# A change to a kernel

A Trainium2 kernel in raw Bass for eight cores. Each change is traced through the code before it is run; then its result is given, and at the end why.

## The inputs

From the reference program:

~~~python
kernel_name = 'mk_dlrm_tower_d1_rec_r8_507c0c'
~~~

The reference program's inputs, by name, type and shape, before any split over the cores:

~~~text
r_dense_x: float32 [2048, 128]
ids: int32 [2048, 26]
tbl_0: float32 [1000, 128]
tbl_1: float32 [1250, 128]
tbl_2: float32 [125000, 128]
tbl_3: float32 [1250, 128]
tbl_4: float32 [1000, 128]
tbl_5: float32 [1250, 128]
tbl_6: float32 [12500, 128]
tbl_7: float32 [1250, 128]
tbl_8: float32 [12500, 128]
tbl_9: float32 [12500, 128]
tbl_10: float32 [12500, 128]
tbl_11: float32 [12500, 128]
tbl_12: float32 [1000, 128]
tbl_13: float32 [1250, 128]
tbl_14: float32 [12500, 128]
tbl_15: float32 [1250, 128]
tbl_16: float32 [1250, 128]
tbl_17: float32 [1000, 128]
tbl_18: float32 [1000, 128]
tbl_19: float32 [12500, 128]
tbl_20: float32 [12500, 128]
tbl_21: float32 [1000, 128]
tbl_22: float32 [1250, 128]
tbl_23: float32 [1250, 128]
tbl_24: float32 [1250, 128]
tbl_25: float32 [1000, 128]
W_top1: float32 [479, 512]
b_top1: float32 [512]
W_top2: float32 [512, 256]
b_top2: float32 [256]
W_top3: float32 [256, 1]
~~~

## The kernel

This version passes the check below.

~~~python
from contextlib import ExitStack
import concourse.bass as bass
from concourse import mybir
F32 = mybir.dt.float32
F32R = mybir.dt.float32r
F16 = mybir.dt.float16
I32 = mybir.dt.int32
ALU = mybir.AluOpType
ACT = mybir.ActivationFunctionType
P = 128
NCORES = 8
NTILE = 2
BLK = NTILE * P
H1, H2 = 512, 256
NH1, NH2 = H1 // P, H2 // P
ROWS = (1000, 1250, 125000, 1250, 1000, 1250, 12500, 1250, 12500, 12500, 12500, 12500, 1000,
        1250, 12500, 1250, 1250, 1000, 1000, 12500, 12500, 1000, 1250, 1250, 1250, 1000)
NF = len(ROWS)
NHOT = 4
HOT = sorted(range(NF), key=lambda f: (ROWS[f], f))[:NHOT]
COLD = [f for f in range(NF) if f not in HOT]
NCOLD = len(COLD)
ORDER = [NF] + COLD + HOT
NEMB = 1 + NCOLD
PITCH = 32
NCH = [-(-ROWS[f] // P) for f in HOT]
CH0 = [sum(NCH[:t]) for t in range(NHOT + 1)]
PAIR = 2
NPAIR_HOT = NHOT // PAIR
assert NHOT % PAIR == 0
NSPLIT = 2
SPLIT_CH = max(NCH)
NPLACE = NPAIR_HOT
PER_BANK = 4
NGROUP = -(-NEMB // PER_BANK)
QUAD = 32
NQ = P // QUAD
SLOT = 64
PER_ZBANK = 512 // SLOT
NZBANK = QUAD // PER_ZBANK
NPART = 2
PART = QUAD // NPART
DOTS = NF
assert 2 * DOTS <= SLOT
NDIRECT = 4
FIRST_DIRECT = NF + 1 - NQ * NDIRECT
NREST = FIRST_DIRECT - 1
assert NREST * NREST <= P
REST, DENSE = NDIRECT, NDIRECT + 1
NSTEP = NDIRECT + 2
REST_FROM = 2
NPAIR = NF * (NF + 1) // 2
def direct_feature(j, k):
    return FIRST_DIRECT + NDIRECT * j + k
EARLY = [("O", 0), ("T", 0, 0), ("O", 1), ("T", 0, 1), ("O", 2), ("T", 0, 2), ("O", 3),
         ("T", 0, 3), ("T", 0, 4), ("T", 0, 5)]
LATE = [("T", 1, g) for g in range(NGROUP)]
FILLS = EARLY + LATE
NEARLY = len(EARLY)
FILL_OF = [FILLS.index(("O", t)) for t in range(NHOT)]
ONES_ROW, SIGN_ROW = NHOT, 32
SPREAD_ROWS = SIGN_ROW + NHOT
assert ONES_ROW < SIGN_ROW
def members(g):
    return range(PER_BANK * g, min(PER_BANK * (g + 1), NEMB))
def cold_members(g):
    return sum(m > 0 for m in members(g))
def pair_tables(j):
    return range(PAIR * j, PAIR * (j + 1))
def hot_runs(j):
    runs, at = [], 0
    for c in range(max(NCH[t] for t in pair_tables(j))):
        ts = [t for t in pair_tables(j) if c < NCH[t]]
        runs.append((c, ts, at))
        at += len(ts)
    return runs
def cols(s):
    return slice(P * s, P * (s + 1))
def last_fill(s):
    return max(n for n, f in enumerate(FILLS) if f[0] == "O" or f[1] == s) + 1
def build(nc, d, cold_tables, hot_tables, out):
    with ExitStack() as ctx:
        def sb(name, shape, dt=F32):
            return ctx.enter_context(nc.sbuf_tensor(name, shape, dt))
        def psum(name):
            return ctx.enter_context(nc.psum_tensor(name, [P, 512], F32))
        def sem(name):
            return ctx.enter_context(nc.semaphore(name))
        ids_lim = sb("ids_lim", [P, NTILE + 2, NCOLD], I32)
        ids_neg = sb("ids_neg", [P, NTILE, NCOLD], I32)
        ids_ok = sb("ids_ok", [P, NTILE, NCOLD], I32)
        hot_lim = sb("hot_lim", [NHOT, BLK + 2], I32)
        hot_ids = sb("hot_ids", [SPREAD_ROWS, BLK], F16)
        spread = sb("spread", [SPREAD_ROWS, NHOT, P], F16)
        behind = sb("behind", [P, NHOT, BLK], F16)
        emb = [sb(f"emb{s}", [P, NEMB, P]) for s in range(NTILE)]
        embT = sb("embT", [P, BLK, PITCH])
        raw = sb("raw", [P, CH0[NHOT], P])
        tab_hi = [sb(f"tab_hi{k}", [P, SPLIT_CH, P], F32R) for k in range(NSPLIT)]
        tab_lo = [sb(f"tab_lo{k}", [P, SPLIT_CH, P], F32R) for k in range(NSPLIT)]
        hot = [sb(f"hot{k}", [P, BLK * max(sum(NCH[t] for t in pair_tables(j)) for j in range(k, NPAIR_HOT, NPLACE))],
                  F32R) for k in range(NPLACE)]
        z = sb("z", [P, NSTEP, BLK])
        rest = sb("rest", [NREST, NREST, P])
        w1_sb = sb("w1_sb", [P, NSTEP, H1])
        w2_sb = sb("w2_sb", [P, NH1, H2])
        w3_sb = sb("w3_sb", [P, NH2])
        b1_sb = sb("b1_sb", [P, NH1])
        b2_sb = sb("b2_sb", [P, NH2])
        ident_sb = sb("ident_sb", [P, P])
        h1 = sb("h1", [P, NH1, BLK])
        h2 = sb("h2", [P, NH2, BLK])
        y = sb("y", [1, BLK])
        tp = [psum(f"tp{k}") for k in range(2)]
        hp = [psum(f"hp{k}") for k in range(2)]
        dots = ctx.enter_context(nc.psum_tensor("dots", [P, QUAD, SLOT], F32))
        zp = [dots[:, PER_ZBANK * k:PER_ZBANK * (k + 1), :].rearrange("p i g -> p (i g)") for k in range(NZBANK)]
        spread_bank = zp + [hp[1]]
        assert NPAIR_HOT <= len(spread_bank)
        def fill_bank(n):
            return (tp + hp)[n % 4] if n < NEARLY else tp[n % 2]
        def layer_bank(s, m):
            return hp[m % 2] if s == 0 else (hp + tp)[m]
        def dot_slots(i0, n):
            return dots[:, i0:i0 + n, 0:2 * DOTS].rearrange("p i (e g) -> p i e g", g=DOTS)
        ids_in = sem("ids_in")
        hot_in = sem("hot_in")
        spread_in = sem("spread_in")
        ident_in = sem("ident_in")
        w1_in = sem("w1_in")
        w2_in = sem("w2_in")
        dense_in = [sem(f"dense_in{s}") for s in range(NTILE)]
        dense_t_in = sem("dense_t_in")
        table_in = [sem(f"table_in{t}") for t in range(NHOT)]
        pad_zero = sem("pad_zero")
        hot_cleared = sem("hot_cleared")
        clamped = sem("clamped")
        hot_clamped = sem("hot_clamped")
        ids_spread = sem("ids_spread")
        behind_ready = sem("behind_ready")
        table_hi = sem("table_hi")
        table_lo = sem("table_lo")
        hot_made = sem("hot_made")
        gathered = [[sem(f"gathered{s}_{g}") for g in range(NGROUP)] for s in range(NTILE)]
        filled = sem("filled")
        emptied = sem("emptied")
        interacted = [sem(f"interacted{s}") for s in range(NTILE)]
        dots_by_vector = [sem(f"dots_by_vector{s}") for s in range(NTILE)]
        dots_by_scalar = [sem(f"dots_by_scalar{s}") for s in range(NTILE)]
        rest_by_vector = [sem(f"rest_by_vector{s}") for s in range(NTILE)]
        rest_by_scalar = [sem(f"rest_by_scalar{s}") for s in range(NTILE)]
        rest_in = [sem(f"rest_in{s}") for s in range(NTILE)]
        h1_full = [sem(f"h1_full{s}") for s in range(NTILE)]
        h1_ready = [sem(f"h1_ready{s}") for s in range(NTILE)]
        h2_full = [sem(f"h2_full{s}") for s in range(NTILE)]
        h2_ready = [sem(f"h2_ready{s}") for s in range(NTILE)]
        y_full = [sem(f"y_full{s}") for s in range(NTILE)]
        y_ready = sem("y_ready")
        stored = sem("stored")
        def hot_chunk(t, c):
            j = t // PAIR
            at = next(at + ts.index(t) for chunk, ts, at in hot_runs(j) if chunk == c)
            return hot[j % NPLACE][:, BLK * at:BLK * (at + 1)]
        def raw_of(t):
            return raw[:, CH0[t]:CH0[t] + NCH[t], :]
        block = ctx.enter_context(nc.Block())
        @block.sync
        def _(sp):
            def load_table(t):
                sp.dma_start(raw_of(t), hot_tables[t].rearrange("(p c) d -> p c d", c=NCH[t])).then_inc(table_in[t], 16)
            def load_dense(s):
                sp.dma_start(emb[s][:, 0, :], d["dense"][cols(s), :]).then_inc(dense_in[s], 16)
            sp.dma_start(ids_lim[:], d["ids_cold"]).then_inc(ids_in, 16)
            sp.dma_start(spread[:], d["spreading"]).then_inc(spread_in, 16)
            load_table(0)
            sp.dma_start(ident_sb[:], d["ident"]).then_inc(ident_in, 16)
            load_table(1)
            load_dense(0)
            for t in range(2, NHOT):
                load_table(t)
            load_dense(1)
            sp.dma_start(w1_sb[:], d["w1"]).then_inc(w1_in, 16)
            sp.dma_start(b1_sb[:], d["b1"]).then_inc(w1_in, 16)
            sp.dma_start(z[:, DENSE, :], d["dense_t"]).then_inc(dense_t_in, 16)
            sp.dma_start(w2_sb[:], d["w2"]).then_inc(w2_in, 16)
            sp.dma_start(b2_sb[:], d["b2"]).then_inc(w2_in, 16)
            sp.dma_start(w3_sb[:], d["w3"]).then_inc(w2_in, 16)
            for s in range(NTILE):
                sp.wait_ge(rest_by_vector[s], NPART)
                sp.wait_ge(rest_by_scalar[s], NPART)
                sp.dma_start(z[0:NREST * NREST, REST, cols(s)], rest[:]).then_inc(rest_in[s], 16)
            sp.wait_ge(y_ready, NTILE)
            sp.dma_start(out, y[:]).then_inc(stored, 16)
            sp.wait_ge(stored, 16)
        @block.gpsimd
        def _(pool):
            nc.gpsimd.memset(embT[:, :, NF + 1:PITCH], 0.0).then_inc(pad_zero, 1)
            pool.wait_ge(clamped, 3)
            for s in range(NTILE):
                for n in range(NCOLD):
                    nc.gpsimd.indirect_dma_start(
                        emb[s][:, 1 + n, :], None, cold_tables[n],
                        bass.IndirectOffsetOnAxis(ids_ok[:, s, n:n + 1], 0),
                    ).then_inc(gathered[s][(1 + n) // PER_BANK], 16)
        def place(copy, s, part, quadrants, rest_done, direct_done):
            for c in quadrants:
                row = QUAD * c + PART * part
                last = copy(rest[:, :, row:row + PART],
                            dot_slots(PART * part, PART)[QUAD * c:QUAD * c + NREST, :, c % 2, 0:NREST
                                                         ].rearrange("a i b -> a b i"))
            last.then_inc(rest_done, 1)
            for c in quadrants:
                row = P * s + QUAD * c + PART * part
                for j in range(NQ):
                    b = direct_feature(j, 0) - 1
                    last = copy(z[QUAD * j:QUAD * (j + 1), 0:NDIRECT, row:row + PART],
                                dot_slots(PART * part, PART)[QUAD * c:QUAD * (c + 1), :, c % 2, b:b + NDIRECT
                                                             ].rearrange("a i b -> a b i"))
            last.then_inc(direct_done, 1)
        @block.scalar
        def _(act):
            act.dma_start(hot_lim[:], d["ids_hot"]).then_inc(hot_in, 16)
            def keep_behind(j):
                act.wait_ge(ids_spread, j + 1)
                nc.scalar.copy(behind[:, PAIR * j:PAIR * (j + 1), :],
                               spread_bank[j][:].rearrange("p (t b) -> p t b", b=BLK)).then_inc(behind_ready, 1)
            def make_high(t):
                act.wait_ge(table_in[t], 16)
                if t >= NSPLIT:
                    act.wait_ge(filled, FILL_OF[t - NSPLIT] + 1)
                nc.scalar.copy(tab_hi[t % NSPLIT][:, 0:NCH[t], :], raw_of(t)).then_inc(table_hi, 1)
            def empty(n):
                act.wait_ge(filled, n + 1)
                bank = fill_bank(n)
                if FILLS[n][0] == "O":
                    nc.scalar.copy(embT[:, :, NEMB + FILLS[n][1]], bank[:, 0:BLK]).then_inc(emptied, 1)
                else:
                    _, s, g = FILLS[n]
                    m = members(g)
                    nc.scalar.copy(embT[:, cols(s), m[0]:m[-1] + 1].rearrange("d b f -> d f b"),
                                   bank[:, 0:P * len(m)].rearrange("d (f b) -> d f b", b=P)).then_inc(emptied, 1)
            def place_dots(s):
                if s > 0:
                    act.wait_ge(rest_in[s - 1], 16)
                for part in range(NPART):
                    act.wait_ge(interacted[s], part + 1)
                    place(nc.scalar.copy, s, part, (2, 3), rest_by_scalar[s], dots_by_scalar[s])
            def relu_first(s, m):
                act.wait_ge(h1_full[s], m + 1)
                nc.scalar.activation(h1[:, m, cols(s)], layer_bank(s, m)[:, 0:P], ACT.Relu, bias=b1_sb[:, m:m + 1]
                                     ).then_inc(h1_ready[s], 1)
            def relu_second(s):
                for n in range(NH2):
                    act.wait_ge(h2_full[s], n + 1)
                    nc.scalar.activation(h2[:, n, cols(s)], zp[n][:, 0:P], ACT.Relu, bias=b2_sb[:, n:n + 1]
                                         ).then_inc(h2_ready[s], 1)
            def output(s):
                act.wait_ge(y_full[s], 1)
                nc.scalar.copy(y[:, cols(s)], zp[2][0:1, 0:P]).then_inc(y_ready, 1)
            for j in range(NPAIR_HOT):
                keep_behind(j)
            rounded = 0
            for n in range(NEARLY):
                while rounded < min(NHOT, NSPLIT) and FILL_OF[rounded] - 1 <= n:
                    make_high(rounded)
                    rounded += 1
                empty(n)
                if rounded >= NSPLIT and rounded < NHOT and n >= FILL_OF[rounded - NSPLIT]:
                    make_high(rounded)
                    rounded += 1
            place_dots(0)
            act.wait_ge(w1_in, 32)
            empty(NEARLY)
            for m in range(NH1):
                relu_first(0, m)
            act.wait_ge(w2_in, 48)
            relu_second(0)
            empty(NEARLY + 1)
            output(0)
            for n in range(NEARLY + 2, len(FILLS)):
                empty(n)
            place_dots(1)
            for m in range(NH1):
                relu_first(1, m)
            relu_second(1)
            output(1)
        @block.vector
        def _(dve):
            nc.vector.memset(hot_ids[:], 1.0).then_inc(hot_cleared, 1)
            dve.wait_ge(ids_in, 16)
            ids_raw = ids_lim[:, 0:NTILE, :]
            rows, top = (ids_lim[:, NTILE + k:NTILE + k + 1, :].broadcast_to([P, NTILE, NCOLD]) for k in range(2))
            nc.vector.scalar_tensor_tensor(out=ids_neg[:], in0=ids_raw, scalar=0, in1=rows,
                                           op0=ALU.is_lt, op1=ALU.mult).then_inc(clamped, 1)
            dve.wait_ge(clamped, 1)
            nc.vector.tensor_tensor(ids_neg[:], ids_raw, ids_neg[:], ALU.add).then_inc(clamped, 1)
            dve.wait_ge(clamped, 2)
            nc.vector.scalar_tensor_tensor(out=ids_ok[:], in0=ids_neg[:], scalar=0, in1=top,
                                           op0=ALU.max, op1=ALU.min).then_inc(clamped, 1)
            dve.wait_ge(hot_in, 16)
            dve.wait_ge(hot_cleared, 1)
            hot_raw, hot_least, hot_top = hot_lim[:, 0:BLK], hot_lim[:, BLK:BLK + 1], hot_lim[:, BLK + 1:BLK + 2]
            nc.vector.tensor_scalar(hot_ids[0:NHOT, :], hot_raw, hot_least, hot_top, ALU.max, ALU.min)
            nc.vector.tensor_scalar(hot_ids[SIGN_ROW:SPREAD_ROWS, :], hot_raw, 0, None, ALU.is_lt
                                    ).then_inc(hot_clamped, 1)
            def make_hot(j):
                dve.wait_ge(behind_ready, j + 1)
                for c, ts, at in hot_runs(j):
                    last = nc.vector.tensor_scalar(
                        hot[j % NPLACE][:, BLK * at:BLK * (at + len(ts))].rearrange("p (t b) -> p t b", b=BLK),
                        behind[:, ts[0]:ts[-1] + 1, :], float(c), None, ALU.is_equal)
                last.then_inc(hot_made, 1)
            def make_low(t):
                dve.wait_ge(table_hi, t + 1)
                if t >= NSPLIT:
                    dve.wait_ge(filled, FILL_OF[t - NSPLIT] + 1)
                half = NCH[t] // 2
                for c in (slice(0, half), slice(half, NCH[t])):
                    last = nc.vector.tensor_tensor(tab_lo[t % NSPLIT][:, c, :], raw_of(t)[:, c, :],
                                                   tab_hi[t % NSPLIT][:, c, :].bitcast(F32), ALU.subtract)
                last.then_inc(table_lo, 1)
            for j in range(NPAIR_HOT):
                make_hot(j)
                for t in pair_tables(j):
                    make_low(t)
            for s in range(NTILE):
                if s > 0:
                    dve.wait_ge(rest_in[s - 1], 16)
                for part in range(NPART):
                    dve.wait_ge(interacted[s], part + 1)
                    place(nc.vector.tensor_copy, s, part, (0, 1), rest_by_vector[s], dots_by_vector[s])
        @block.tensor
        def _(pe):
            pe.wait_ge(spread_in, 16)
            pe.wait_ge(hot_clamped, 1)
            for t in range(NHOT):
                j, k = divmod(t, PAIR)
                last = nc.tensor.matmul(spread_bank[j][:, BLK * k:BLK * (k + 1)], spread[:, t, :], hot_ids[:],
                                        start=True, stop=True)
                if k == PAIR - 1:
                    last.then_inc(ids_spread, 1)
            def fill(n):
                bank = fill_bank(n)
                if FILLS[n][0] == "O":
                    t = FILLS[n][1]
                    pe.wait_ge(hot_made, t // PAIR + 1)
                    pe.wait_ge(table_lo, t + 1)
                else:
                    _, s, g = FILLS[n]
                    pe.wait_ge(gathered[s][g], 16 * cold_members(g))
                    if g == 0:
                        pe.wait_ge(dense_in[s], 16)
                before = [e for e in range(n) if fill_bank(e) is bank]
                if before:
                    pe.wait_ge(emptied, before[-1] + 1)
                if FILLS[n][0] == "O":
                    for c in range(NCH[t]):
                        nc.tensor.matmul(bank[:, 0:BLK], tab_hi[t % NSPLIT][:, c, :], hot_chunk(t, c),
                                         start=(c == 0), stop=False)
                        last = nc.tensor.matmul(bank[:, 0:BLK], tab_lo[t % NSPLIT][:, c, :], hot_chunk(t, c),
                                                start=False, stop=(c == NCH[t] - 1))
                else:
                    for k, m in enumerate(members(g)):
                        last = nc.tensor.transpose(bank[:, P * k:P * (k + 1)], emb[s][:, m, :], ident_sb[:])
                last.then_inc(filled, 1)
            def interact(s):
                pe.wait_ge(emptied, last_fill(s))
                for i in range(QUAD):
                    for h in range(2):
                        b = P * s + 2 * QUAD * h + 2 * i
                        last = nc.tensor.matmul(
                            dot_slots(i, 1)[2 * QUAD * h:2 * QUAD * (h + 1), 0, :, :],
                            embT[:, b:b + 2, :].rearrange("d e f -> d (e f)"), embT[:, b:b + 2, 1:NF + 1],
                            start=True, stop=True)
                    if i % PART == PART - 1:
                        last.then_inc(interacted[s], 1)
            def layer_part(s, m, k):
                rows = NREST * NREST if k == REST else P
                return nc.tensor.matmul(layer_bank(s, m)[:, 0:P], w1_sb[0:rows, k, P * m:P * (m + 1)],
                                        z[0:rows, k, cols(s)], start=(k == DENSE), stop=(k == REST))
            def first_layer(s, m):
                for k in range(NDIRECT):
                    layer_part(s, m, k)
            def second_layer(s):
                for m in range(NH1):
                    pe.wait_ge(h1_ready[s], m + 1)
                    for n in range(NH2):
                        last = nc.tensor.matmul(zp[n][:, 0:P], w2_sb[:, m, P * n:P * (n + 1)], h1[:, m, cols(s)],
                                                start=(m == 0), stop=(m == NH1 - 1))
                        if m == NH1 - 1:
                            last.then_inc(h2_full[s], 1)
            def output(s):
                pe.wait_ge(h2_ready[s], NH2)
                for n in range(NH2):
                    last = nc.tensor.matmul(zp[2][0:1, 0:P], w3_sb[:, n:n + 1], h2[:, n, cols(s)],
                                            start=(n == 0), stop=(n == NH2 - 1))
                last.then_inc(y_full[s], 1)
            pe.wait_ge(ident_in, 16)
            for n in range(NEARLY):
                if n == 3:
                    pe.wait_ge(behind_ready, NPAIR_HOT)
                fill(n)
            pe.wait_ge(pad_zero, 1)
            interact(0)
            fill(NEARLY)
            pe.wait_ge(w1_in, 32)
            pe.wait_ge(dense_t_in, 16)
            pe.wait_ge(dots_by_vector[0], NPART)
            pe.wait_ge(dots_by_scalar[0], NPART)
            for m in range(NH1):
                if m >= 2:
                    pe.wait_ge(h1_ready[0], m - 1)
                layer_part(0, m, DENSE)
                first_layer(0, m)
                if m == 0:
                    pe.wait_ge(rest_in[0], 16)
                layer_part(0, m, REST).then_inc(h1_full[0], 1)
            pe.wait_ge(w2_in, 48)
            second_layer(0)
            fill(NEARLY + 1)
            output(0)
            for n in range(NEARLY + 2, len(FILLS)):
                fill(n)
            pe.wait_ge(y_ready, 1)
            interact(1)
            for m in range(NH1):
                layer_part(1, m, DENSE)
            pe.wait_ge(dots_by_vector[1], NPART)
            pe.wait_ge(dots_by_scalar[1], NPART)
            for m in range(NH1):
                first_layer(1, m)
                if m < REST_FROM:
                    continue
                if m == REST_FROM:
                    pe.wait_ge(rest_in[1], 16)
                for done in range(0 if m == REST_FROM else m, m + 1):
                    layer_part(1, done, REST).then_inc(h1_full[1], 1)
            second_layer(1)
            output(1)
def pair_row(f, g):
    return f * (2 * NF + 1 - f) // 2 + g - f - 1
def kernel(**inputs):
    import numpy as np
    import concourse.bacc as bacc
    from concourse.bass_utils import run_bass_kernel_spmd
    ids = np.asarray(inputs["ids"])
    dense = np.asarray(inputs["r_dense_x"])
    batch = ids.shape[0]
    assert batch == NCORES * BLK
    w1 = np.asarray(inputs["W_top1"])
    w1_laid = np.zeros((NSTEP, P, H1), w1.dtype)
    for j in range(NQ):
        for k in range(NDIRECT):
            b = direct_feature(j, k)
            for a in range(b):
                w1_laid[k, QUAD * j + a] = w1[pair_row(*sorted((ORDER[a], ORDER[b])))]
    for b in range(1, NREST + 1):
        for a in range(b):
            w1_laid[REST, NREST * a + b - 1] = w1[pair_row(*sorted((ORDER[a], ORDER[b])))]
    w1_laid[DENSE] = w1[NPAIR:]
    spread = np.zeros((SPREAD_ROWS, NHOT, P), np.float16)
    for t in range(NHOT):
        spread[t, t] = 1
        spread[ONES_ROW, t] = -NCH[t] * np.arange(P)
        spread[SIGN_ROW + t, t] = ROWS[HOT[t]]
    limit = np.broadcast_to(np.array([[ROWS[f] for f in COLD], [ROWS[f] - 1 for f in COLD]], np.int32), (P, 2, NCOLD))
    hot_limit = np.array([[-ROWS[f], ROWS[f] - 1] for f in HOT], np.int32)
    same = {
        "w1": np.ascontiguousarray(w1_laid.transpose(1, 0, 2)),
        "b1": np.ascontiguousarray(np.asarray(inputs["b_top1"]).reshape(NH1, P).T),
        "w2": np.ascontiguousarray(np.asarray(inputs["W_top2"]).reshape(NH1, P, H2).transpose(1, 0, 2)),
        "b2": np.ascontiguousarray(np.asarray(inputs["b_top2"]).reshape(NH2, P).T),
        "w3": np.ascontiguousarray(np.asarray(inputs["W_top3"]).reshape(NH2, P).T),
        "ident": np.eye(P, dtype=np.float32),
        "spreading": spread,
    }
    for f in COLD:
        same[f"tbl_{f}"] = np.ascontiguousarray(inputs[f"tbl_{f}"])
    for t, f in enumerate(HOT):
        padded = np.zeros((P * NCH[t], P), np.float32)
        padded[:ROWS[f]] = inputs[f"tbl_{f}"]
        same[f"tbl_{f}"] = padded
    in_maps = []
    for core in range(NCORES):
        mine = slice(BLK * core, BLK * (core + 1))
        cold = ids[mine][:, COLD].reshape(NTILE, P, NCOLD).transpose(1, 0, 2)
        in_maps.append({
            "ids_cold": np.ascontiguousarray(np.concatenate([cold, limit], axis=1)),
            "ids_hot": np.ascontiguousarray(np.concatenate([ids[mine][:, HOT].T, hot_limit], axis=1)),
            "dense": np.ascontiguousarray(dense[mine]),
            "dense_t": np.ascontiguousarray(dense[mine].reshape(NTILE, 2, QUAD, 2, P).transpose(4, 0, 1, 3, 2)
                                            .reshape(P, BLK)),
            **same,
        })
    nc = bacc.Bacc("TRN2", target_bir_lowering=False, num_devices=NCORES)
    d = {name: nc.dram_tensor(name, a.shape, mybir.dt.from_np(a.dtype), kind="ExternalInput").ap()
         for name, a in in_maps[0].items()}
    out = nc.dram_tensor("out", (1, BLK), F32, kind="ExternalOutput").ap()
    build(nc, d, [d[f"tbl_{f}"] for f in COLD], [d[f"tbl_{f}"] for f in HOT], out)
    r = run_bass_kernel_spmd(nc, in_maps, core_ids=list(range(NCORES)))
    outs = [r.results[core]["out"].reshape(NTILE, 2, 2, QUAD).transpose(0, 1, 3, 2) for core in range(NCORES)]
    return np.concatenate([o.reshape(BLK, 1) for o in outs], axis=0)
~~~

## The check

Each version is built for the chip and then run in the instruction-level simulator with its race detector on. The run must end, and the outputs must be finite and agree with the reference within bounds. A version can fail by a data race, a semaphore race, a deadlock, NaN or inf, wrong values, a read of memory that it has not written, or a refusal by the build. The simulator fills memory that was never written with NaN and refuses most reads of bytes that still belong to an earlier tile. The race detector takes semaphore waits and drains, with what follows from them, as order. Queue order serves between TensorE's matmuls and transposes, except in the row-tile case below; on another engine it does not order a compute instruction's write after an earlier compute instruction's read, whatever the distance. It also counts as data races, when nothing orders them, two engines on one PSUM bank and 32-partition quadrant, reads included; two matmuls from different row tiles of one tiling mode into one bank and quadrant; and two Pool instructions in which different Q7 cores both read or both write the same 16 partitions, the cores being counted from each operand's start partition. A wait on an engine's compute instruction covers its earlier compute instructions. Most reads of SBUF or PSUM bytes last written under another tensor's name are refused, padding included.

## Change 1, to the kernel above

~~~diff
--- before.py
+++ after.py
@@ -16,23 +16,25 @@
 ROWS = (1000, 1250, 125000, 1250, 1000, 1250, 12500, 1250, 12500, 12500, 12500, 12500, 1000,
         1250, 12500, 1250, 1250, 1000, 1000, 12500, 12500, 1000, 1250, 1250, 1250, 1000)
 NF = len(ROWS)
-NHOT = 4
+NHOT = 10
 HOT = sorted(range(NF), key=lambda f: (ROWS[f], f))[:NHOT]
 COLD = [f for f in range(NF) if f not in HOT]
 NCOLD = len(COLD)
 ORDER = [NF] + COLD + HOT
-NEMB = 1 + NCOLD
 PITCH = 32
 NCH = [-(-ROWS[f] // P) for f in HOT]
 CH0 = [sum(NCH[:t]) for t in range(NHOT + 1)]
+LOADS = [[0], [1], [2, 3, 4], [5, 6, 7], [8, 9]]
+LOAD_OF = {t: n for n, ts in enumerate(LOADS) for t in ts}
 PAIR = 2
 NPAIR_HOT = NHOT // PAIR
 assert NHOT % PAIR == 0
-NSPLIT = 2
+NSPLIT = 3
 SPLIT_CH = max(NCH)
-NPLACE = NPAIR_HOT
+NPLACE = 2
 PER_BANK = 4
-NGROUP = -(-NEMB // PER_BANK)
+NGROUP = NCOLD // PER_BANK
+assert NCOLD % PER_BANK == 0
 QUAD = 32
 NQ = P // QUAD
 SLOT = 64
@@ -48,13 +50,12 @@
 assert NREST * NREST <= P
 REST, DENSE = NDIRECT, NDIRECT + 1
 NSTEP = NDIRECT + 2
-REST_FROM = 2
 NPAIR = NF * (NF + 1) // 2
 def direct_feature(j, k):
     return FIRST_DIRECT + NDIRECT * j + k
-EARLY = [("O", 0), ("T", 0, 0), ("O", 1), ("T", 0, 1), ("O", 2), ("T", 0, 2), ("O", 3),
-         ("T", 0, 3), ("T", 0, 4), ("T", 0, 5)]
-LATE = [("T", 1, g) for g in range(NGROUP)]
+EARLY = [("O", 0), ("O", 1), ("T", 0, 0), ("O", 2), ("T", 0, 1), ("O", 3), ("T", 0, 2), ("O", 4), ("O", 5),
+         ("T", 0, 3), ("O", 6), ("T", 1, 0), ("O", 7), ("T", 1, 1), ("O", 8), ("O", 9)]
+LATE = [("T", 1, 2), ("T", 1, 3)]
 FILLS = EARLY + LATE
 NEARLY = len(EARLY)
 FILL_OF = [FILLS.index(("O", t)) for t in range(NHOT)]
@@ -62,9 +63,7 @@
 SPREAD_ROWS = SIGN_ROW + NHOT
 assert ONES_ROW < SIGN_ROW
 def members(g):
-    return range(PER_BANK * g, min(PER_BANK * (g + 1), NEMB))
-def cold_members(g):
-    return sum(m > 0 for m in members(g))
+    return range(PER_BANK * g, PER_BANK * (g + 1))
 def pair_tables(j):
     return range(PAIR * j, PAIR * (j + 1))
 def hot_runs(j):
@@ -76,9 +75,18 @@
     return runs
 def cols(s):
     return slice(P * s, P * (s + 1))
+def laid_out(**widths):
+    at, parts = 0, {}
+    for name, width in widths.items():
+        parts[name] = slice(at, at + width)
+        at += width
+    return parts, at
+EARLY_PARTS, EARLY_WIDTH = laid_out(ident=P, dense_t=BLK)
+WEIGHT_PARTS, WEIGHT_WIDTH = laid_out(w1=NSTEP * H1 - H1, w2=NH1 * H2, w3=NH2, b1=NH1, b2=NH2, w1_dense=H1)
+SPREAD_PARTS, SPREAD_WIDTH = laid_out(ids=BLK + 2, weights=NHOT * P // 2)
 def last_fill(s):
     return max(n for n, f in enumerate(FILLS) if f[0] == "O" or f[1] == s) + 1
-def build(nc, d, cold_tables, hot_tables, out):
+def build(nc, d, cold_tables, out):
     with ExitStack() as ctx:
         def sb(name, shape, dt=F32):
             return ctx.enter_context(nc.sbuf_tensor(name, shape, dt))
@@ -89,25 +97,27 @@
         ids_lim = sb("ids_lim", [P, NTILE + 2, NCOLD], I32)
         ids_neg = sb("ids_neg", [P, NTILE, NCOLD], I32)
         ids_ok = sb("ids_ok", [P, NTILE, NCOLD], I32)
-        hot_lim = sb("hot_lim", [NHOT, BLK + 2], I32)
+        hot_load = sb("hot_load_sb", [SPREAD_ROWS, SPREAD_WIDTH], I32)
+        hot_lim = hot_load[0:NHOT, SPREAD_PARTS["ids"]]
+        spread = hot_load[:, SPREAD_PARTS["weights"]].bitcast(F16).rearrange("r (t p) -> r t p", p=P)
         hot_ids = sb("hot_ids", [SPREAD_ROWS, BLK], F16)
-        spread = sb("spread", [SPREAD_ROWS, NHOT, P], F16)
         behind = sb("behind", [P, NHOT, BLK], F16)
-        emb = [sb(f"emb{s}", [P, NEMB, P]) for s in range(NTILE)]
+        emb = [sb(f"emb{s}", [P, NCOLD, P]) for s in range(NTILE)]
         embT = sb("embT", [P, BLK, PITCH])
         raw = sb("raw", [P, CH0[NHOT], P])
         tab_hi = [sb(f"tab_hi{k}", [P, SPLIT_CH, P], F32R) for k in range(NSPLIT)]
         tab_lo = [sb(f"tab_lo{k}", [P, SPLIT_CH, P], F32R) for k in range(NSPLIT)]
         hot = [sb(f"hot{k}", [P, BLK * max(sum(NCH[t] for t in pair_tables(j)) for j in range(k, NPAIR_HOT, NPLACE))],
                   F32R) for k in range(NPLACE)]
-        z = sb("z", [P, NSTEP, BLK])
-        rest = sb("rest", [NREST, NREST, P])
-        w1_sb = sb("w1_sb", [P, NSTEP, H1])
-        w2_sb = sb("w2_sb", [P, NH1, H2])
-        w3_sb = sb("w3_sb", [P, NH2])
-        b1_sb = sb("b1_sb", [P, NH1])
-        b2_sb = sb("b2_sb", [P, NH2])
-        ident_sb = sb("ident_sb", [P, P])
+        rest = [emb[s][0:NREST, 0:NREST, :] for s in range(NTILE)]
+        early_sb = sb("early_sb", [P, EARLY_WIDTH])
+        ident_sb, dense_t = (early_sb[:, EARLY_PARTS[name]] for name in ("ident", "dense_t"))
+        z = sb("z", [P, DENSE, BLK])
+        weights_sb = sb("weights_sb", [P, WEIGHT_WIDTH])
+        w1_sb, w2_sb, w3_sb, b1_sb, b2_sb, w1_dense = (weights_sb[:, WEIGHT_PARTS[name]] for name in
+                                                       ("w1", "w2", "w3", "b1", "b2", "w1_dense"))
+        w1_sb = w1_sb.rearrange("p (k h) -> p k h", h=H1)
+        w2_sb = w2_sb.rearrange("p (m h) -> p m h", h=H2)
         h1 = sb("h1", [P, NH1, BLK])
         h2 = sb("h2", [P, NH2, BLK])
         y = sb("y", [1, BLK])
@@ -120,18 +130,19 @@
         def fill_bank(n):
             return (tp + hp)[n % 4] if n < NEARLY else tp[n % 2]
         def layer_bank(s, m):
-            return hp[m % 2] if s == 0 else (hp + tp)[m]
+            return ((hp + tp)[m] if s == 0 else zp[m])[:, 0:P]
+        def second_bank(s, n):
+            return (hp, tp)[s][n][:, 0:P]
+        def out_bank(s):
+            return (hp, tp)[s][0][0:1, 0:P]
         def dot_slots(i0, n):
             return dots[:, i0:i0 + n, 0:2 * DOTS].rearrange("p i (e g) -> p i e g", g=DOTS)
         ids_in = sem("ids_in")
         hot_in = sem("hot_in")
-        spread_in = sem("spread_in")
-        ident_in = sem("ident_in")
-        w1_in = sem("w1_in")
-        w2_in = sem("w2_in")
-        dense_in = [sem(f"dense_in{s}") for s in range(NTILE)]
-        dense_t_in = sem("dense_t_in")
-        table_in = [sem(f"table_in{t}") for t in range(NHOT)]
+        early_in = sem("early_in")
+        weights_in = sem("weights_in")
+        tables_in = [sem(f"tables_in{n}") for n in range(len(LOADS))]
+        dense_put = sem("dense_put")
         pad_zero = sem("pad_zero")
         hot_cleared = sem("hot_cleared")
         clamped = sem("clamped")
@@ -162,33 +173,24 @@
             at = next(at + ts.index(t) for chunk, ts, at in hot_runs(j) if chunk == c)
             return hot[j % NPLACE][:, BLK * at:BLK * (at + 1)]
         def raw_of(t):
-            return raw[:, CH0[t]:CH0[t] + NCH[t], :]
+            return raw[:, CH0[t]:CH0[t + 1], :]
         block = ctx.enter_context(nc.Block())
         @block.sync
         def _(sp):
-            def load_table(t):
-                sp.dma_start(raw_of(t), hot_tables[t].rearrange("(p c) d -> p c d", c=NCH[t])).then_inc(table_in[t], 16)
-            def load_dense(s):
-                sp.dma_start(emb[s][:, 0, :], d["dense"][cols(s), :]).then_inc(dense_in[s], 16)
+            def load_tables(n):
+                chunks = slice(CH0[LOADS[n][0]], CH0[LOADS[n][-1] + 1])
+                sp.dma_start(raw[:, chunks, :], d["hot_tables"][:, chunks, :]).then_inc(tables_in[n], 16)
             sp.dma_start(ids_lim[:], d["ids_cold"]).then_inc(ids_in, 16)
-            sp.dma_start(spread[:], d["spreading"]).then_inc(spread_in, 16)
-            load_table(0)
-            sp.dma_start(ident_sb[:], d["ident"]).then_inc(ident_in, 16)
-            load_table(1)
-            load_dense(0)
-            for t in range(2, NHOT):
-                load_table(t)
-            load_dense(1)
-            sp.dma_start(w1_sb[:], d["w1"]).then_inc(w1_in, 16)
-            sp.dma_start(b1_sb[:], d["b1"]).then_inc(w1_in, 16)
-            sp.dma_start(z[:, DENSE, :], d["dense_t"]).then_inc(dense_t_in, 16)
-            sp.dma_start(w2_sb[:], d["w2"]).then_inc(w2_in, 16)
-            sp.dma_start(b2_sb[:], d["b2"]).then_inc(w2_in, 16)
-            sp.dma_start(w3_sb[:], d["w3"]).then_inc(w2_in, 16)
+            load_tables(0)
+            load_tables(1)
+            sp.dma_start(early_sb[:], d["early"]).then_inc(early_in, 16)
+            for n in range(2, len(LOADS)):
+                load_tables(n)
+            sp.dma_start(weights_sb[:], d["weights"]).then_inc(weights_in, 16)
             for s in range(NTILE):
                 sp.wait_ge(rest_by_vector[s], NPART)
                 sp.wait_ge(rest_by_scalar[s], NPART)
-                sp.dma_start(z[0:NREST * NREST, REST, cols(s)], rest[:]).then_inc(rest_in[s], 16)
+                sp.dma_start(z[0:NREST * NREST, REST, cols(s)], rest[s]).then_inc(rest_in[s], 16)
             sp.wait_ge(y_ready, NTILE)
             sp.dma_start(out, y[:]).then_inc(stored, 16)
             sp.wait_ge(stored, 16)
@@ -199,13 +201,13 @@
             for s in range(NTILE):
                 for n in range(NCOLD):
                     nc.gpsimd.indirect_dma_start(
-                        emb[s][:, 1 + n, :], None, cold_tables[n],
+                        emb[s][:, n, :], None, cold_tables[n],
                         bass.IndirectOffsetOnAxis(ids_ok[:, s, n:n + 1], 0),
-                    ).then_inc(gathered[s][(1 + n) // PER_BANK], 16)
+                    ).then_inc(gathered[s][n // PER_BANK], 16)
         def place(copy, s, part, quadrants, rest_done, direct_done):
             for c in quadrants:
                 row = QUAD * c + PART * part
-                last = copy(rest[:, :, row:row + PART],
+                last = copy(rest[s][:, :, row:row + PART],
                             dot_slots(PART * part, PART)[QUAD * c:QUAD * c + NREST, :, c % 2, 0:NREST
                                                          ].rearrange("a i b -> a b i"))
             last.then_inc(rest_done, 1)
@@ -219,13 +221,13 @@
             last.then_inc(direct_done, 1)
         @block.scalar
         def _(act):
-            act.dma_start(hot_lim[:], d["ids_hot"]).then_inc(hot_in, 16)
+            act.dma_start(hot_load[:], d["hot_load"]).then_inc(hot_in, 16)
             def keep_behind(j):
                 act.wait_ge(ids_spread, j + 1)
                 nc.scalar.copy(behind[:, PAIR * j:PAIR * (j + 1), :],
                                spread_bank[j][:].rearrange("p (t b) -> p t b", b=BLK)).then_inc(behind_ready, 1)
             def make_high(t):
-                act.wait_ge(table_in[t], 16)
+                act.wait_ge(tables_in[LOAD_OF[t]], 16)
                 if t >= NSPLIT:
                     act.wait_ge(filled, FILL_OF[t - NSPLIT] + 1)
                 nc.scalar.copy(tab_hi[t % NSPLIT][:, 0:NCH[t], :], raw_of(t)).then_inc(table_hi, 1)
@@ -233,30 +235,27 @@
                 act.wait_ge(filled, n + 1)
                 bank = fill_bank(n)
                 if FILLS[n][0] == "O":
-                    nc.scalar.copy(embT[:, :, NEMB + FILLS[n][1]], bank[:, 0:BLK]).then_inc(emptied, 1)
+                    nc.scalar.copy(embT[:, :, 1 + NCOLD + FILLS[n][1]], bank[:, 0:BLK]).then_inc(emptied, 1)
                 else:
                     _, s, g = FILLS[n]
                     m = members(g)
-                    nc.scalar.copy(embT[:, cols(s), m[0]:m[-1] + 1].rearrange("d b f -> d f b"),
+                    nc.scalar.copy(embT[:, cols(s), 1 + m[0]:2 + m[-1]].rearrange("d b f -> d f b"),
                                    bank[:, 0:P * len(m)].rearrange("d (f b) -> d f b", b=P)).then_inc(emptied, 1)
-            def place_dots(s):
-                if s > 0:
-                    act.wait_ge(rest_in[s - 1], 16)
-                for part in range(NPART):
-                    act.wait_ge(interacted[s], part + 1)
-                    place(nc.scalar.copy, s, part, (2, 3), rest_by_scalar[s], dots_by_scalar[s])
+            def place_dots(s, part):
+                act.wait_ge(interacted[s], part + 1)
+                place(nc.scalar.copy, s, part, (2, 3), rest_by_scalar[s], dots_by_scalar[s])
             def relu_first(s, m):
                 act.wait_ge(h1_full[s], m + 1)
-                nc.scalar.activation(h1[:, m, cols(s)], layer_bank(s, m)[:, 0:P], ACT.Relu, bias=b1_sb[:, m:m + 1]
+                nc.scalar.activation(h1[:, m, cols(s)], layer_bank(s, m), ACT.Relu, bias=b1_sb[:, m:m + 1]
                                      ).then_inc(h1_ready[s], 1)
             def relu_second(s):
                 for n in range(NH2):
                     act.wait_ge(h2_full[s], n + 1)
-                    nc.scalar.activation(h2[:, n, cols(s)], zp[n][:, 0:P], ACT.Relu, bias=b2_sb[:, n:n + 1]
+                    nc.scalar.activation(h2[:, n, cols(s)], second_bank(s, n), ACT.Relu, bias=b2_sb[:, n:n + 1]
                                          ).then_inc(h2_ready[s], 1)
             def output(s):
                 act.wait_ge(y_full[s], 1)
-                nc.scalar.copy(y[:, cols(s)], zp[2][0:1, 0:P]).then_inc(y_ready, 1)
+                nc.scalar.copy(y[:, cols(s)], out_bank(s)).then_inc(y_ready, 1)
             for j in range(NPAIR_HOT):
                 keep_behind(j)
             rounded = 0
@@ -268,20 +267,20 @@
                 if rounded >= NSPLIT and rounded < NHOT and n >= FILL_OF[rounded - NSPLIT]:
                     make_high(rounded)
                     rounded += 1
-            place_dots(0)
-            act.wait_ge(w1_in, 32)
-            empty(NEARLY)
+            for part in range(NPART):
+                place_dots(0, part)
+            for n in range(NEARLY, len(FILLS)):
+                empty(n)
+            for part in range(NPART):
+                place_dots(1, part)
+            act.wait_ge(weights_in, 16)
             for m in range(NH1):
                 relu_first(0, m)
-            act.wait_ge(w2_in, 48)
-            relu_second(0)
-            empty(NEARLY + 1)
-            output(0)
-            for n in range(NEARLY + 2, len(FILLS)):
-                empty(n)
-            place_dots(1)
             for m in range(NH1):
                 relu_first(1, m)
+                if m == 1:
+                    relu_second(0)
+            output(0)
             relu_second(1)
             output(1)
         @block.vector
@@ -305,6 +304,8 @@
                                     ).then_inc(hot_clamped, 1)
             def make_hot(j):
                 dve.wait_ge(behind_ready, j + 1)
+                if j >= NPLACE:
+                    dve.wait_ge(filled, FILL_OF[PAIR * (j - NPLACE) + PAIR - 1] + 1)
                 for c, ts, at in hot_runs(j):
                     last = nc.vector.tensor_scalar(
                         hot[j % NPLACE][:, BLK * at:BLK * (at + len(ts))].rearrange("p (t b) -> p t b", b=BLK),
@@ -321,17 +322,21 @@
                 last.then_inc(table_lo, 1)
             for j in range(NPAIR_HOT):
                 make_hot(j)
+                if j == 1:
+                    dve.wait_ge(early_in, 16)
+                    for s in range(NTILE):
+                        nc.vector.tensor_copy(embT[:, cols(s), 0].rearrange("d (h i e) -> d h e i", h=2, e=2),
+                                              dense_t[:, cols(s)].rearrange("d (h e i) -> d h e i", h=2, e=2)
+                                              ).then_inc(dense_put, 1)
                 for t in pair_tables(j):
                     make_low(t)
             for s in range(NTILE):
-                if s > 0:
-                    dve.wait_ge(rest_in[s - 1], 16)
                 for part in range(NPART):
                     dve.wait_ge(interacted[s], part + 1)
                     place(nc.vector.tensor_copy, s, part, (0, 1), rest_by_vector[s], dots_by_vector[s])
         @block.tensor
         def _(pe):
-            pe.wait_ge(spread_in, 16)
+            pe.wait_ge(hot_in, 16)
             pe.wait_ge(hot_clamped, 1)
             for t in range(NHOT):
                 j, k = divmod(t, PAIR)
@@ -347,9 +352,7 @@
                     pe.wait_ge(table_lo, t + 1)
                 else:
                     _, s, g = FILLS[n]
-                    pe.wait_ge(gathered[s][g], 16 * cold_members(g))
-                    if g == 0:
-                        pe.wait_ge(dense_in[s], 16)
+                    pe.wait_ge(gathered[s][g], 16 * PER_BANK)
                 before = [e for e in range(n) if fill_bank(e) is bank]
                 if before:
                     pe.wait_ge(emptied, before[-1] + 1)
@@ -361,80 +364,68 @@
                                                 start=False, stop=(c == NCH[t] - 1))
                 else:
                     for k, m in enumerate(members(g)):
-                        last = nc.tensor.transpose(bank[:, P * k:P * (k + 1)], emb[s][:, m, :], ident_sb[:])
+                        last = nc.tensor.transpose(bank[:, P * k:P * (k + 1)], emb[s][:, m, :], ident_sb)
                 last.then_inc(filled, 1)
-            def interact(s):
-                pe.wait_ge(emptied, last_fill(s))
-                for i in range(QUAD):
+            def interact(s, part):
+                if part == 0:
+                    pe.wait_ge(emptied, last_fill(s))
+                    pe.wait_ge(dense_put, s + 1)
+                if s > 0:
+                    pe.wait_ge(dots_by_vector[s - 1], part + 1)
+                    pe.wait_ge(dots_by_scalar[s - 1], part + 1)
+                for i in range(PART * part, PART * (part + 1)):
                     for h in range(2):
                         b = P * s + 2 * QUAD * h + 2 * i
                         last = nc.tensor.matmul(
                             dot_slots(i, 1)[2 * QUAD * h:2 * QUAD * (h + 1), 0, :, :],
                             embT[:, b:b + 2, :].rearrange("d e f -> d (e f)"), embT[:, b:b + 2, 1:NF + 1],
                             start=True, stop=True)
-                    if i % PART == PART - 1:
-                        last.then_inc(interacted[s], 1)
-            def layer_part(s, m, k):
-                rows = NREST * NREST if k == REST else P
-                return nc.tensor.matmul(layer_bank(s, m)[:, 0:P], w1_sb[0:rows, k, P * m:P * (m + 1)],
-                                        z[0:rows, k, cols(s)], start=(k == DENSE), stop=(k == REST))
+                last.then_inc(interacted[s], 1)
             def first_layer(s, m):
+                columns = slice(P * m, P * (m + 1))
+                nc.tensor.matmul(layer_bank(s, m), w1_dense[:, columns], dense_t[:, cols(s)], start=True, stop=False)
                 for k in range(NDIRECT):
-                    layer_part(s, m, k)
+                    nc.tensor.matmul(layer_bank(s, m), w1_sb[:, k, columns], z[:, k, cols(s)],
+                                     start=False, stop=False)
+                pe.wait_ge(rest_in[s], 16)
+                nc.tensor.matmul(layer_bank(s, m), w1_sb[0:NREST * NREST, REST, columns],
+                                 z[0:NREST * NREST, REST, cols(s)], start=False, stop=True).then_inc(h1_full[s], 1)
             def second_layer(s):
-                for m in range(NH1):
-                    pe.wait_ge(h1_ready[s], m + 1)
-                    for n in range(NH2):
-                        last = nc.tensor.matmul(zp[n][:, 0:P], w2_sb[:, m, P * n:P * (n + 1)], h1[:, m, cols(s)],
+                for n in range(NH2):
+                    for m in range(NH1):
+                        pe.wait_ge(h1_ready[s], m + 1)
+                        last = nc.tensor.matmul(second_bank(s, n), w2_sb[:, m, P * n:P * (n + 1)], h1[:, m, cols(s)],
                                                 start=(m == 0), stop=(m == NH1 - 1))
-                        if m == NH1 - 1:
-                            last.then_inc(h2_full[s], 1)
+                    last.then_inc(h2_full[s], 1)
             def output(s):
                 pe.wait_ge(h2_ready[s], NH2)
                 for n in range(NH2):
-                    last = nc.tensor.matmul(zp[2][0:1, 0:P], w3_sb[:, n:n + 1], h2[:, n, cols(s)],
+                    last = nc.tensor.matmul(out_bank(s), w3_sb[:, n:n + 1], h2[:, n, cols(s)],
                                             start=(n == 0), stop=(n == NH2 - 1))
                 last.then_inc(y_full[s], 1)
-            pe.wait_ge(ident_in, 16)
+            pe.wait_ge(early_in, 16)
             for n in range(NEARLY):
                 if n == 3:
                     pe.wait_ge(behind_ready, NPAIR_HOT)
                 fill(n)
             pe.wait_ge(pad_zero, 1)
-            interact(0)
-            fill(NEARLY)
-            pe.wait_ge(w1_in, 32)
-            pe.wait_ge(dense_t_in, 16)
-            pe.wait_ge(dots_by_vector[0], NPART)
-            pe.wait_ge(dots_by_scalar[0], NPART)
+            for part in range(NPART):
+                interact(0, part)
+            for n in range(NEARLY, len(FILLS)):
+                fill(n)
+            for part in range(NPART):
+                interact(1, part)
+            pe.wait_ge(weights_in, 16)
             for m in range(NH1):
-                if m >= 2:
-                    pe.wait_ge(h1_ready[0], m - 1)
-                layer_part(0, m, DENSE)
                 first_layer(0, m)
-                if m == 0:
-                    pe.wait_ge(rest_in[0], 16)
-                layer_part(0, m, REST).then_inc(h1_full[0], 1)
-            pe.wait_ge(w2_in, 48)
-            second_layer(0)
-            fill(NEARLY + 1)
-            output(0)
-            for n in range(NEARLY + 2, len(FILLS)):
-                fill(n)
-            pe.wait_ge(y_ready, 1)
-            interact(1)
-            for m in range(NH1):
-                layer_part(1, m, DENSE)
             pe.wait_ge(dots_by_vector[1], NPART)
             pe.wait_ge(dots_by_scalar[1], NPART)
-            for m in range(NH1):
-                first_layer(1, m)
-                if m < REST_FROM:
-                    continue
-                if m == REST_FROM:
-                    pe.wait_ge(rest_in[1], 16)
-                for done in range(0 if m == REST_FROM else m, m + 1):
-                    layer_part(1, done, REST).then_inc(h1_full[1], 1)
+            first_layer(1, 0)
+            first_layer(1, 1)
+            second_layer(0)
+            first_layer(1, 2)
+            output(0)
+            first_layer(1, 3)
             second_layer(1)
             output(1)
 def pair_row(f, g):
@@ -448,7 +439,7 @@
     batch = ids.shape[0]
     assert batch == NCORES * BLK
     w1 = np.asarray(inputs["W_top1"])
-    w1_laid = np.zeros((NSTEP, P, H1), w1.dtype)
+    w1_laid = np.zeros((DENSE, P, H1), w1.dtype)
     for j in range(NQ):
         for k in range(NDIRECT):
             b = direct_feature(j, k)
@@ -457,7 +448,6 @@
     for b in range(1, NREST + 1):
         for a in range(b):
             w1_laid[REST, NREST * a + b - 1] = w1[pair_row(*sorted((ORDER[a], ORDER[b])))]
-    w1_laid[DENSE] = w1[NPAIR:]
     spread = np.zeros((SPREAD_ROWS, NHOT, P), np.float16)
     for t in range(NHOT):
         spread[t, t] = 1
@@ -465,38 +455,47 @@
         spread[SIGN_ROW + t, t] = ROWS[HOT[t]]
     limit = np.broadcast_to(np.array([[ROWS[f] for f in COLD], [ROWS[f] - 1 for f in COLD]], np.int32), (P, 2, NCOLD))
     hot_limit = np.array([[-ROWS[f], ROWS[f] - 1] for f in HOT], np.int32)
+    def whole(parts, width, **arrays):
+        laid = np.zeros((P, width), np.float32)
+        for name, part in parts.items():
+            if name in arrays:
+                laid[:, part] = arrays[name]
+        return laid
+    hot_tables = np.zeros((P, CH0[NHOT], P), np.float32)
+    for t, f in enumerate(HOT):
+        padded = np.zeros((P * NCH[t], P), np.float32)
+        padded[:ROWS[f]] = inputs[f"tbl_{f}"]
+        hot_tables[:, CH0[t]:CH0[t + 1]] = padded.reshape(P, NCH[t], P)
     same = {
-        "w1": np.ascontiguousarray(w1_laid.transpose(1, 0, 2)),
-        "b1": np.ascontiguousarray(np.asarray(inputs["b_top1"]).reshape(NH1, P).T),
-        "w2": np.ascontiguousarray(np.asarray(inputs["W_top2"]).reshape(NH1, P, H2).transpose(1, 0, 2)),
-        "b2": np.ascontiguousarray(np.asarray(inputs["b_top2"]).reshape(NH2, P).T),
-        "w3": np.ascontiguousarray(np.asarray(inputs["W_top3"]).reshape(NH2, P).T),
-        "ident": np.eye(P, dtype=np.float32),
-        "spreading": spread,
+        "hot_tables": hot_tables,
+        "weights": whole(
+            WEIGHT_PARTS, WEIGHT_WIDTH,
+            w1=w1_laid.transpose(1, 0, 2).reshape(P, -1), w1_dense=w1[NPAIR:],
+            w2=np.asarray(inputs["W_top2"]).reshape(NH1, P, H2).transpose(1, 0, 2).reshape(P, -1),
+            w3=np.asarray(inputs["W_top3"]).reshape(NH2, P).T,
+            b1=np.asarray(inputs["b_top1"]).reshape(NH1, P).T, b2=np.asarray(inputs["b_top2"]).reshape(NH2, P).T),
     }
     for f in COLD:
         same[f"tbl_{f}"] = np.ascontiguousarray(inputs[f"tbl_{f}"])
-    for t, f in enumerate(HOT):
-        padded = np.zeros((P * NCH[t], P), np.float32)
-        padded[:ROWS[f]] = inputs[f"tbl_{f}"]
-        same[f"tbl_{f}"] = padded
     in_maps = []
     for core in range(NCORES):
         mine = slice(BLK * core, BLK * (core + 1))
         cold = ids[mine][:, COLD].reshape(NTILE, P, NCOLD).transpose(1, 0, 2)
+        hot_load = np.zeros((SPREAD_ROWS, SPREAD_WIDTH), np.int32)
+        hot_load[0:NHOT, SPREAD_PARTS["ids"]] = np.concatenate([ids[mine][:, HOT].T, hot_limit], axis=1)
+        hot_load[:, SPREAD_PARTS["weights"]] = spread.reshape(SPREAD_ROWS, -1).view(np.int32)
+        dense_t = dense[mine].reshape(NTILE, 2, QUAD, 2, P).transpose(4, 0, 1, 3, 2).reshape(P, BLK)
         in_maps.append({
             "ids_cold": np.ascontiguousarray(np.concatenate([cold, limit], axis=1)),
-            "ids_hot": np.ascontiguousarray(np.concatenate([ids[mine][:, HOT].T, hot_limit], axis=1)),
-            "dense": np.ascontiguousarray(dense[mine]),
-            "dense_t": np.ascontiguousarray(dense[mine].reshape(NTILE, 2, QUAD, 2, P).transpose(4, 0, 1, 3, 2)
-                                            .reshape(P, BLK)),
+            "hot_load": hot_load,
+            "early": whole(EARLY_PARTS, EARLY_WIDTH, ident=np.eye(P), dense_t=dense_t),
             **same,
         })
     nc = bacc.Bacc("TRN2", target_bir_lowering=False, num_devices=NCORES)
     d = {name: nc.dram_tensor(name, a.shape, mybir.dt.from_np(a.dtype), kind="ExternalInput").ap()
          for name, a in in_maps[0].items()}
     out = nc.dram_tensor("out", (1, BLK), F32, kind="ExternalOutput").ap()
-    build(nc, d, [d[f"tbl_{f}"] for f in COLD], [d[f"tbl_{f}"] for f in HOT], out)
+    build(nc, d, [d[f"tbl_{f}"] for f in COLD], out)
     r = run_bass_kernel_spmd(nc, in_maps, core_ids=list(range(NCORES)))
     outs = [r.results[core]["out"].reshape(NTILE, 2, 2, QUAD).transpose(0, 1, 3, 2) for core in range(NCORES)]
     return np.concatenate([o.reshape(BLK, 1) for o in outs], axis=0)
~~~

### Trace

1. Hunks in order.
- Constants: `NHOT` 4 to 10, `LOADS` and `LOAD_OF` added, `NSPLIT` 3, `NPLACE` 2, `NGROUP` 4, new `EARLY`/`LATE`.
- `members` starts at the first cold feature; `laid_out` packs columns.
- Buffers: `hot_load`, `early_sb` and `weights_sb` replace separate tensors; `emb` loses its dense row; `rest` becomes a view of `emb[s]`; `z` loses `DENSE`.
- Banks: `layer_bank`, `second_bank`, `out_bank`. Semaphores: `early_in`, `weights_in`, `tables_in`, `dense_put`.
- Queues: fewer SP loads; ACT order; a DVE dense copy and a `filled` wait in `make_hot`; PE `interact` by part, then the layers at the end.
- Host packing.

2. Constants. `ROWS` has seven tables of 1000 and ten of 1250, so `HOT` is seven of 1000 and three of 1250. `NCH` is 8 seven times, then 10 three times; `CH0[10]` = 86. `NCOLD` = 16 and `NGROUP` = 4. `SPREAD_ROWS` = 42 and `ONES_ROW` = 10 < 32. `NPAIR_HOT` = 5, equal to the five entries of `spread_bank` (four `zp`, then `hp[1]`). Both asserts hold.

3. SBUF bytes per partition. raw 44032; emb 16384; embT 32768; tab_hi and tab_lo 30720. hot: pairs need 16, 16, 16, 18, 20 chunks, so 20480 + 18432 = 38912. behind 5120; z 5120; early 1536; weights 4104 words = 16416; h1, h2 and y 7168; hot_load 898 words = 3592; hot_ids 512; ids 512. The sum is 202792. The Trainium skill gives about 208 KiB usable, 212992. It fits with about 10 KB left.

4. `hot_load`. `spread` takes words 258..897, 640 words, which are 1280 fp16 = 10 × 128; the host writes `spread.reshape(...).view(np.int32)` there. The start is a whole number of fp16 elements and the last dim is contiguous, so the bitcast has a regular shape. PE waits `hot_in` 16 before reading it, and DVE waits `hot_in` before reading the ids. Rows 11..31 of `hot_ids` are 1.0 from the memset, against zero weights. Values reach at most 1270 in magnitude, exact in fp16.

5. Tables. `padded.reshape(P, NCH[t], P)` puts row p·NCH+c at partition p, chunk c, as the old rearrange did. The load for n=2 covers chunks 16..39, tables 2 to 4. `make_high(t)` waits `tables_in[LOAD_OF[t]]`; `make_low` reads `raw` after `table_hi`, which follows that wait.

6. Reuse of the split and hot buffers. `FILL_OF` is 0,1,3,5,7,8,10,12,14,15. `make_high(3)` waits `filled` 1, after fill 0 read `tab_hi[0]`. DVE's read of it preceded `table_lo` 1, which fill 0 waited for. `make_low(9)` waits `filled` 11, fill 10 being O6. `make_hot(2)`, `(3)` and `(4)` wait `filled` 2, 6 and 9, the last readers of pairs 0, 1 and 2. The slot of `hot_chunk` agrees: pair 3 has runs at 16 and 17 for table 7 alone, inside 18.

7. Can the three queues block each other? ACT: n=0 makes highs 0 and 1 and empties 0; n=1 empties; n=2 makes high 2 before empty(2), then high 3; n=3 gives 4; n=4 gives 5; n=5 gives 6; n=7 gives 7; n=8 gives 8; n=10 gives 9. Fill 3 (O2) needs `table_lo` 3, hence `table_hi` 3: made at n=2. Fill 7 (O4) needs `table_lo` 5, from high 4, and `hot_made` 3, needing `filled` 2. Fill 12 (O7) needs `table_lo` 8: high 7 was made after empty(7), and DVE needs `filled` 8. Fill 14 needs `hot_made` 5 (`filled` 9) and high 8; fill 15 needs high 9 and `filled` 11. No cycle. DVE's `early_in` wait depends only on a load. ACT runs all five `keep_behind` first, so PE's `behind_ready` 5 at n==3 is reachable and protects `hp[1]`, the bank of fill 3.

8. Fill banks. Fill n needs the empty of n-4. Fill 16 uses `tp[0]`, last used by fill 12, so `emptied` 13; fill 17 uses `tp[1]`, fill 13, so 14. Both are reached before ACT waits for fill 16.

9. Who writes each `embT` column? Column 0 by the dense copy, 1..16 by T fills (`1 + m[0]:2 + m[-1]`), 17..26 by O fills, 27..31 by the Pool memset. The dense copy reads (h e i) and writes (h i e); the host transpose gives (s,h,e,i), and batch row 64h+2i+e is right. Each side has three free dims. `interact(0,0)` waits `emptied` 16, `dense_put` 1 and `pad_zero`; `interact(1,0)` waits 18 and 2.

10. Does `rest[s]` inside `emb[s]` race? Its writes follow `interacted[s]`. PE's earlier transposes of `emb[s]` are covered, because `last_fill(0)` = 16 includes T(0,3) and `last_fill(1)` = 18 includes T(1,3). Each transpose waited `gathered` 64, all four gathers of its group. The tensor name stays the same. ACT and DVE write disjoint column ranges, and SP waits for both before the DMA. The source is 10 partitions × 10 × 128, contiguous inside the partition as before, to 100 × 128. The old waits on `rest_in[s-1]` are not needed with one view per tile.

11. `dots` reuse. `interact(1, part)` waits both `dots_by_*[0]` at part+1, and a part owns slots 0..15 (banks 0,1) or 16..31 (banks 2,3). The direct copies come after the rest copies in each queue, so the increment covers both. ACT and DVE read different quadrants.

12. Layer banks. `layer_bank(0,m)` is hp0, hp1, tp0, tp1, all emptied since PE passed `emptied` 18. `layer_bank(1,m)` is `zp[m]`, written after `dots_by_*[1]` reach 2. `second_bank(0,0)` = hp0 is first written after `h1_ready[0]` 1, so its relu has read it; hp1 after 4. `second_bank(1,n)` = tp follows the earlier wait of `h1_ready[0]` 4. `out_bank(0)` = hp0 and `out_bank(1)` = tp0 follow `h2_ready` 2. No bank pairs an ACT read with a PE write.

13. Tail order. PE: first(0,0..3), first(1,0..1), second(0), first(1,2), output(0), first(1,3), second(1), output(1). ACT: relu(0,0..3), relu(1,0), relu(1,1), relu_second(0), relu(1,2), relu(1,3), output(0), relu_second(1), output(1). PE's output(0) needs relu_second(0), which needs only second(0). ACT's relu(1,3) needs first(1,3), after that. `rest_in[1]` needs `place_dots(1)`, which both engines run earlier. It ends.

14. Host packing. `w1` is 5 × 512 = 2560 columns, `w1_dense` rows 351..478 are 128, `REST` = 4 is inside both `w1_sb` and `z`. `ORDER` matches the `embT` columns. All of `weights_sb` and `early_sb` is written, and PE and ACT wait `weights_in` before reading weights and biases.

15. Forecast. No fault was found. The riskiest new access is `rest[s]` over `emb[s]`, closed by `pe.wait_ge(emptied, last_fill(s))` ahead of `interacted[s]`; the int32-to-fp16 bitcast is the remaining small doubt. The version is expected to pass.

Verdict before the run: it passes the check (chance of passing: 88 in 100).

### Result

The version passed the check. It also gave the right result on a Trainium2 chip.

## Why change 1 passed

A near version failed with a data race:

~~~text
PsumBankConflict: PSUM bank conflict (core 0): Activation READ(hp0) and the earlier PE WRITE(hp0) both use PSUM bank 2, partitions 0-31, and nothing orders them: the earlier instruction is PE instruction #358 and engine Activation is only synchronized with PE instructions through #348.
Prior Instruction I-884 :  PE Matmult out=[dt.float32@hp0_set+256:[[512, 128], [1, 128]]] in=[dt.float32@z_set+512:[[1280, 128], [1, 128]], dt.float32@weights_sb_set+1280:[[4104, 128], [1, 128]]] start_tensor_calc=False stop_tensor_calc=False tile_size=(128, 128) tile_position=(0, 0) 
[cut]
~~~

From that version to this one:

~~~diff
--- before.py
+++ after.py
@@ -131,9 +131,9 @@
             return (tp + hp)[n % 4] if n < NEARLY else tp[n % 2]
         def layer_bank(s, m):
-            return hp[s][:, P * m:P * (m + 1)]
+            return ((hp + tp)[m] if s == 0 else zp[m])[:, 0:P]
         def second_bank(s, n):
-            return tp[s][:, P * n:P * (n + 1)]
+            return (hp, tp)[s][n][:, 0:P]
         def out_bank(s):
-            return tp[s][0:1, P * NH2:P * (NH2 + 1)]
+            return (hp, tp)[s][0][0:1, 0:P]
         def dot_slots(i0, n):
             return dots[:, i0:i0 + n, 0:2 * DOTS].rearrange("p i (e g) -> p i e g", g=DOTS)
~~~

The change broke most easily in the tail, where layer outputs share PSUM with ACT reads.

- In the near version `layer_bank` returned `hp[s][:, P * m:P * (m + 1)]`, so all four first-layer outputs of tile 0 lay in one bank.
- `first_layer` has no wait on `h1_ready`. PE therefore went on to m = 2 while ACT could be reading an earlier output of `hp0`.
- The message names that write: output `hp0_set+256`, operands `z_set+512` and `weights_sb_set+1280`, which is tile 0, m = 2, k = 2. The ACT reader is `relu_first(0, 0)`: 342 matmuls and transposes come before the tail, so #348, the last PE instruction that ACT has waited for, is the `REST` matmul of m = 0, and #358 is the m = 2, k = 2 matmul ten later.
- Different columns do not help. The rule, from the check's text and the Trainium skill's PSUM page, goes by bank and 32-partition quadrant, reads included.

`return ((hp + tp)[m] if s == 0 else zp[m])[:, 0:P]` gives each m its own bank, so PE writes another bank while ACT reads. Reuse is ordered by waits:

- `second_bank(0, 0)` is `hp[0]`, first written after `pe.wait_ge(h1_ready[s], m + 1)` with m = 0, and `hp[1]` after the value 4.
- `second_bank(1, n)` is `tp[n]`, after tile 0's value 4.
- `out_bank` follows `pe.wait_ge(h2_ready[s], NH2)`.
- Tile 1's `zp[m]` follows both `dots_by_*[1]` waits.

The trace in hindsight. The forecast was right, and step 12 decided it: it assigned each output its bank and each reuse its wait, which is what the near version broke. Step 13's order shows those waits can all be met.

Recounted: 202792 bytes, `FILL_OF`, the ACT rounding order, `emptied` 13 and 14 for the last two fills, and the `filled` waits 2, 6 and 9.

Step 15 ranked `rest[s]` over `emb[s]` as the riskiest access, while the only printed failure lay in step 12's banks. The passing result settles its doubt about the int32-to-fp16 bitcast, and the space sum of step 3. No step rested on left-out lines.

To carry over. When matmul outputs are regrouped or several are packed into one PSUM bank, list for each bank every PE write and every ACT or DVE read and the wait between them; two engines on disjoint columns of one bank on the same quadrant count as a conflict when nothing orders them.
